# A change to a kernel

A Trainium2 kernel in raw Bass. Each change is traced through the code before it is run; then its result is given, and at the end why.

## The inputs

From the reference program:

~~~python
kernel_name = 'mk_gnn_resnorm_d1_gnn_r32_1f46d2'
_drawn_inputs = setup_inputs
def setup_inputs(seed: int=0):
    np.random.seed(seed)
    _w = jnp.asarray
    def _rec_inputs():
        import jax
        import jax.numpy as jnp
        _gk = jax.random.key(seed)
        x = -0.0003713 + 1 * jax.random.normal(jax.random.fold_in(_gk, 1), (50000, 128), jnp.float32)
        _s = jax.random.randint(jax.random.fold_in(_gk, 2), (25000,), 0, 50000, jnp.int32)
        _d = jax.random.randint(jax.random.fold_in(_gk, 3), (25000,), 0, 50000, jnp.int32)
        _loop = jnp.arange(50000, dtype=jnp.int32)
        src = jnp.concatenate([_s, _d, _loop])
        dst = jnp.concatenate([_d, _s, _loop])
        _o = jnp.argsort(dst, stable=True)
        src = src[_o]
        dst = dst[_o]
        return (x, src, dst)
    x, src, dst = _rec_inputs()
    def _L0_gnn_setup():
        import jax, jax.numpy as jnp
        import numpy as np
        NUM_NODES = 3125
        NUM_EDGES = 50000
        IN_DIM = 128
        OUT_DIM = 128
        key = jax.random.key(seed)
        k_x, k_e, k_ws, k_bs, k_wn, k_bn = jax.random.split(key, 6)
        bound = 1.0 / np.sqrt(IN_DIM)
        return {'x': jax.random.normal(k_x, (NUM_NODES, IN_DIM), dtype=jnp.float32), 'W_self': jax.random.uniform(k_ws, (OUT_DIM, IN_DIM), jnp.float32, -bound, bound), 'b_self': jax.random.uniform(k_bs, (OUT_DIM,), jnp.float32, -bound, bound), 'W_neigh': jax.random.uniform(k_wn, (OUT_DIM, IN_DIM), jnp.float32, -bound, bound), 'b_neigh': jax.random.uniform(k_bn, (OUT_DIM,), jnp.float32, -bound, bound), 'edge_index': jax.random.randint(k_e, (2, NUM_EDGES), 0, NUM_NODES, dtype=jnp.int64)}
    _L0_gnn_all = _L0_gnn_setup()
    _L0_gnn_in = {k: v for k, v in _L0_gnn_all.items() if k in ('W_self', 'b_self', 'W_neigh', 'b_neigh')}
    del _L0_gnn_all
    return {'x': x, 'src': src, 'dst': dst, 'L0_gnn_W_self': _L0_gnn_in['W_self'], 'L0_gnn_b_self': _L0_gnn_in['b_self'], 'L0_gnn_W_neigh': _L0_gnn_in['W_neigh'], 'L0_gnn_b_neigh': _L0_gnn_in['b_neigh']}
def setup_inputs(seed=0):
    import zlib
    import numpy as np
    out = dict(_drawn_inputs(seed))
    spreads = {}
    factors = {}
    for name, (base, spread) in spreads.items():
        noise = np.random.default_rng([zlib.crc32(name.encode()), seed]).standard_normal(out[name].shape)
        drawn = base * np.exp(spread * noise) if base else spread * noise
        out[name] = jnp.asarray(drawn.astype(out[name].dtype))
    for name, factor in factors.items():
        out[name] = (out[name] * factor).astype(out[name].dtype)
    return out
~~~

## The kernel

This version passes the check below. Parts that the changes do not touch are left out, as marked.

~~~python
import numpy as np
import concourse.bass as bass
from concourse import mybir
from contextlib import ExitStack
FP32 = mybir.dt.float32
BF16 = mybir.dt.bfloat16
INT32 = mybir.dt.int32
ALU = mybir.AluOpType
ACT = mybir.ActivationFunctionType
AXIS_X = mybir.AxisListType.X
P = 128
NODES, DIM, EDGES = 50000, 128, 100000
EPS = 1e-5
EDGE_ROWS = 125
EDGE_COLS = EDGES // EDGE_ROWS
BLOCK = 200
BLOCKS = EDGES // BLOCK
BLOCKS_PER_ROW = EDGE_COLS // BLOCK
TILES = -(-NODES // P)
LAST_ROWS = NODES - (TILES - 1) * P
PACKED = EDGES - NODES
CHUNKS = -(-PACKED // P)
COLUMNS = 4
SPREAD = 99
ENTRIES = SPREAD * COLUMNS
WINDOW = 312
SHIFT_BITS = 8
HIGH_BITS = -(1 << 16)
PAD = 400
NO_NODE = 65535
AT_ONCE = 2
TRIO = 3
TRIOS = -(-TILES // TRIO)
FIRST_TRIOS = SPREAD // TRIO
DEEP = 4
PARTS = 3
BIAS_ROWS = (TRIO + 1) * PARTS
SPAN = 192
PAIR = 2
LONGEST = WINDOW - P
LAP = 4096
MARGIN = SPAN
LAPS = -(-NODES // LAP)
DRIFT = 640
TIGHT_DRIFT = 384
END_DRIFT = 192
TIGHT_CHUNKS = 42
END_CHUNKS = 9
RING = 96
GATHER_SEMS = 8
SUM_BANKS = 4
LOAD = 8
GEN_EDGES = 125
GEN_STEPS = EDGES // GEN_EDGES
GEN_ROWS = 125
GEN_TILES = NODES // GEN_ROWS
ZERO_ROWS = 28
SUM_ROWS = 14 * P * ZERO_ROWS
def gnn_kernel(nc, x, src, dst, w_self, b_self, w_neigh, b_neigh, out):
    with ExitStack() as ctx:
        def sb(name, shape, dtype=FP32):
            return ctx.enter_context(nc.sbuf_tensor(name, shape, dtype))
        def sem(name):
            return ctx.enter_context(nc.semaphore(name))
        weights = build_constants(nc, sb, sem, w_self, b_self, w_neigh, b_neigh)
        with ExitStack() as fast:
            build_common_case(nc, fast, weights, x, src, dst, out)
        with ExitStack() as general:
            build_general_case(nc, general, weights, x, src, dst, out)
def drift_of(chunk):
    from_end = min(chunk, CHUNKS - chunk)
    return END_DRIFT if from_end <= END_CHUNKS else TIGHT_DRIFT if from_end <= TIGHT_CHUNKS else DRIFT
def chunks_starting_below(node):
    return 1 + max(c for c in range(CHUNKS) if P * c - drift_of(c) < node)
def whole_pairs(chunks):
    return min(CHUNKS, -(-chunks // PAIR) * PAIR)
def sums_needed(trio):
    return chunks_starting_below(P * TRIO * (trio + 1))
def sums_ahead(trio):
    return whole_pairs(sums_needed(min(trio, TRIOS - 1)) + PAIR)
def lap_joined_after(lap):
    return chunks_starting_below(lap * LAP)
def lap_read_by(lap):
    return min(TRIOS - 1, (lap * LAP + MARGIN - 1) // (P * TRIO))
def lap_reused_from(lap):
    return -(-((lap + 1) * LAP - DRIFT - SPAN + 1) // P)
class Constants:
    pass
def build_constants(nc, sb, sem, w_self, b_self, w_neigh, b_neigh):
# ... lines 90 to 106 left out
    k.bias_part = sb("bias_part", [1, 3, 2, DIM], BF16)
    k.bias = sb("bias", [BIAS_ROWS, TRIO, DIM], BF16)
    k.row0 = sb("row0", [P, P])
    k.is_row0 = sb("is_row0", [P, 1])
# ... lines 111 to 114 left out
def return_sems(k, sem):
    k.iotas = sem("iotas")
    k.weights_landed = sem("weights_landed")
    k.bn_landed = sem("bn_landed")
    k.consts_made = sem("consts_made")
    k.weights_turned = sem("weights_turned")
    k.weights_copied = sem("weights_copied")
    k.parts_made = sem("parts_made")
    k.parts_landed = sem("parts_landed")
def build_common_case(nc, ctx, k, x, src, dst, out):
    def sb(name, shape, dtype=FP32):
        return ctx.enter_context(nc.sbuf_tensor(name, shape, dtype))
    def sem(name):
        return ctx.enter_context(nc.semaphore(name))
    def scratch(name, shape, dtype):
        return nc.dram_tensor(name, shape, dtype, kind="Internal").ap()
# ... lines 131 to 158 left out
    dst_window = sb("dst_window", [SPREAD, COLUMNS, WINDOW + 1], INT32)
    tile_dst = sb("tile_dst", [SPREAD, COLUMNS, WINDOW + 1], INT32)
    words = [sb(f"words{i}", [SPREAD, AT_ONCE, WINDOW], INT32) for i in range(2)]
    flag = sb("flag", [SPREAD, AT_ONCE, WINDOW])
    moves = sb("moves", [SPREAD, AT_ONCE, WINDOW], INT32)
    first_dst = sb("first_dst", [SPREAD, COLUMNS])
    pair_field = sb("pair_field", [SPREAD, 2, COLUMNS, P], INT32)
    pair_value = sb("pair_value", [SPREAD, 2, COLUMNS, P])
    chunk_src = sb("chunk_src", [P, ENTRIES], INT32)
    chunk_dst = sb("chunk_dst", [P, ENTRIES])
    first_node = sb("first_node", [P, ENTRIES])
    local = sb("local", [P, ENTRIES])
    carry = sb("carry", [P, ENTRIES])
    offset_all = sb("offset_all", [1, ENTRIES], INT32)
    offsets = sb("offsets", [1, ENTRIES + LOAD], INT32)
    raw_at = sb("raw_at", [SPREAD, WINDOW])
    kept_in_tile = sb("kept_in_tile", [SPREAD, COLUMNS])
    degrees = sb("degrees", [SPREAD, COLUMNS, P], BF16)
    expected = sb("expected", [1, CHUNKS])
    gap = sb("gap", [1, CHUNKS])
    faults = sb("faults", [1, 8])
    unused = sb("unused", [1, CHUNKS])
    columns = sb("columns", [P, SPAN + 2])
    ring = sb("ring", [P, RING, DIM])
    x_in = [sb(f"x_in{i}", [P, TRIO, DIM]) for i in range(DEEP)]
    pick = [sb(f"pick{i}", [P, TRIO, SPAN + 2]) for i in range(DEEP)]
    sums_t = sb("sums_t", [P, LAP + MARGIN])
    x_t = [sb(f"x_t{i}", [P, TRIO, P]) for i in range(2)]
    degrees_t = [sb(f"degrees_t{i}", [BIAS_ROWS, P], BF16) for i in range(DEEP)]
    y = [sb(f"y{i}", [P, TRIO, DIM]) for i in range(DEEP)]
    stats = [sb(f"stats{i}", [P, TRIO, 6]) for i in range(DEEP)]
    mean_var = [sb(f"mean_var{i}", [P, TRIO, 2]) for i in range(DEEP)]
    std = [sb(f"std{i}", [P, TRIO]) for i in range(DEEP)]
    rstd = [sb(f"rstd{i}", [P, TRIO]) for i in range(DEEP)]
    minus_mean = [sb(f"minus_mean{i}", [P, TRIO]) for i in range(DEEP)]
    result = [sb(f"result{i}", [P, TRIO, DIM]) for i in range(DEEP)]
    bank = [ctx.enter_context(nc.psum_tensor(f"bank{i}", [P, 512], FP32)) for i in range(8)]
    sum_bank, xt_bank, h_bank, list_bank = bank[0:4], bank[4], bank[5:7], bank[7]
    ends_bank = bank[0:2]
    edges_landed = sem("edges_landed")
    next_landed = sem("next_landed")
    next_set = sem("next_set")
    pads_set = sem("pads_set")
    padded_stored = sem("padded_stored")
    ends_landed = sem("ends_landed")
    ends_known = sem("ends_known")
    ends_spread = sem("ends_spread")
    blocks_found = sem("blocks_found")
    block_landed = [sem(f"block_landed{i}") for i in range(2 * COLUMNS)]
    places_found = sem("places_found")
    window_landed = [sem(f"window_landed{i}") for i in range(COLUMNS)]
    tile_window_landed = [sem(f"tile_window_landed{i}") for i in range(COLUMNS)]
    fields_done = sem("fields_done")
    fields_turned = sem("fields_turned")
    chunks_known = sem("chunks_known")
    firsts_spread = sem("firsts_spread")
    offsets_known = sem("offsets_known")
    locals_known = sem("locals_known")
    degrees_done = sem("degrees_done")
    degrees_stored = sem("degrees_stored")
    dve_order = sem("dve_order")
    checks_done = sem("checks_done")
    checks_summed = sem("checks_summed")
    gathered = [sem(f"gathered{i}") for i in range(GATHER_SEMS)]
    sums_cleared = sem("sums_cleared")
    x_landed = [sem(f"x_landed{i}") for i in range(DEEP)]
    degrees_landed = [sem(f"degrees_landed{i}") for i in range(DEEP)]
    pick_built = sem("pick_built")
    chunks_summed = sem("chunks_summed")
    sums_placed = sem("sums_placed")
    laps_joined = sem("laps_joined")
    laps_cleared = sem("laps_cleared")
    xt_turned = sem("xt_turned")
    xt_copied = sem("xt_copied")
    h_done = sem("h_done")
    y_done = sem("y_done")
    stats_done = sem("stats_done")
    mean_var_done = sem("mean_var_done")
    std_done = sem("std_done")
    rstd_done = sem("rstd_done")
    norm_ready = sem("norm_ready")
    result_done = sem("result_done")
    stored = [sem(f"stored{i}") for i in range(DEEP)]
    def tiles_of(tau):
        return (1, LAST_ROWS) if tau == TRIOS - 1 else (TRIO, P)
    def chunks_of(tau):
        return range(tau * TRIO, min(tau * TRIO + TRIO, CHUNKS))
    def rows_of(dram, tau):
        tiles, rows = tiles_of(tau)
        first = tau * TRIO * P
        return dram[first:first + (tiles - 1) * P + rows, :].rearrange("(t p) d -> p t d", t=tiles)
    def gathers_upto(tau):
        return 16 * (TRIO * (tau // GATHER_SEMS) + len(chunks_of(tau)))
    joined_at = {(lap * LAP) // (P * TRIO): lap for lap in range(1, LAPS)}
    cleared_at = {lap_read_by(lap): lap for lap in range(LAPS - 1)}
    with nc.Block() as block_:
        @block_.sync
        def _(sp):
            sp.dma_start(end_dst[:], dst.rearrange("(b e) -> b e", e=BLOCK)[:, BLOCK - 1:BLOCK].rearrange("b o -> o b"),
                         allow_slow_non_contiguous=True).then_inc(ends_landed, 16)
            for padded, edges in ((dst_padded, dst), (src_padded, src)):
                sp.dma_start(padded[0:EDGES, :].rearrange("(p e) o -> p (e o)", p=EDGE_ROWS),
                             edges.rearrange("(p e) -> p e", p=EDGE_ROWS)).then_inc(padded_stored, 16)
            sp.wait_ge(pads_set, 2)
            for a, padded in enumerate((src_padded, dst_padded)):
                sp.dma_start(padded[EDGES:EDGES + PAD, :].rearrange("e o -> o e"), pads[:, a, :]).then_inc(padded_stored, 16)
            sp.dma_start(k.ws[:], w_self).then_inc(k.weights_landed, 16)
            sp.dma_start(k.wn[:], w_neigh).then_inc(k.weights_landed, 16)
            sp.dma_start(k.bs_row[:], b_self.rearrange("(a d) -> a d", a=1)).then_inc(k.weights_landed, 16)
            sp.dma_start(k.bn_row[:], b_neigh.rearrange("(a d) -> a d", a=1)).then_inc(k.weights_landed, 16)
            sp.dma_start(k.bn[:], b_neigh.rearrange("(a d) -> a d", a=1).partition_broadcast(P)).then_inc(k.bn_landed, 16)
            def load_x(tau):
                if tau >= DEEP:
                    sp.wait_ge(y_done, tau - DEEP + 1)
                sp.dma_start(x_in[tau % DEEP][0:tiles_of(tau)[1], 0:tiles_of(tau)[0], :], rows_of(x, tau)).then_inc(x_landed[tau % DEEP], 16)
            def load_degrees(tau):
                tiles, _ = tiles_of(tau)
                if tau >= DEEP:
                    sp.wait_ge(h_done, tau - DEEP + 1)
                sp.dma_start(degrees_t[tau % DEEP][0:tiles * PARTS, :],
                             degrees_dram[tau * TRIO * PARTS:(tau * TRIO + tiles) * PARTS, :]).then_inc(degrees_landed[tau % DEEP], 16)
            def store_degrees(part, j0, j1):
                sp.wait_ge(degrees_done, part)
                for j in range(j0, j1):
                    sp.dma_start(degrees_dram[j * SPREAD * PARTS:(j + 1) * SPREAD * PARTS, :].rearrange("(p a) n -> p a n", a=PARTS),
                                 degrees[:, j, :].unsqueeze(1).to_broadcast([SPREAD, PARTS, P])).then_inc(degrees_stored, 16)
                sp.wait_ge(degrees_stored, 16 * j1)
            def store(tau):
                tiles, rows = tiles_of(tau)
                sp.wait_ge(result_done, tau + 1)
                sp.dma_start(rows_of(out, tau), result[tau % DEEP][0:rows, 0:tiles, :]).then_inc(stored[tau % DEEP], 16)
            for tau in range(DEEP):
                load_x(tau)
            sp.dma_start(edge_src[:], src.rearrange("(p e) -> p e", p=EDGE_ROWS)).then_inc(edges_landed, 16)
            sp.dma_start(edge_dst[:, 0:EDGE_COLS], dst.rearrange("(p e) -> p e", p=EDGE_ROWS)).then_inc(edges_landed, 16)
            sp.wait_ge(next_set, 1)
            sp.dma_start(edge_dst[0:EDGE_ROWS - 1, EDGE_COLS:EDGE_COLS + 1],
                         dst.rearrange("(p e) -> p e", p=EDGE_ROWS)[1:EDGE_ROWS, 0:1],
                         allow_slow_non_contiguous=True).then_inc(next_landed, 16)
            sp.wait_ge(k.parts_made, 3)
            for q in range(TRIO):
                sp.dma_start(k.bias[q * PARTS:(q + 1) * PARTS, q, :], k.bias_part[:, :, 0, :]).then_inc(k.parts_landed, 16)
                sp.dma_start(k.bias[TRIO * PARTS:BIAS_ROWS, q, :], k.bias_part[:, :, 1, :]).then_inc(k.parts_landed, 16)
            store_degrees(1, 0, 1)
            for tau in range(DEEP):
# ... lines 304 to 317 left out
        def _(pool):
            def iota(out_, pattern, multiplier, base=0):
                return nc.gpsimd.iota(out_, pattern, base=base, channel_multiplier=multiplier, allow_small_or_imprecise_dtypes=True)
            iota(end_at[:], [[BLOCK, BLOCKS]], 0, BLOCK - 1).then_inc(k.iotas, 1)
            iota(limit[:], [[P * SPREAD, COLUMNS]], P).then_inc(k.iotas, 1)
            iota(k.column[:], [[1, P]], 0).then_inc(k.iotas, 1)
            iota(k.partition[:], [[1, 1]], 1).then_inc(k.iotas, 1)
            iota(raw_at[:], [[1, WINDOW]], 0).then_inc(k.iotas, 1)
            iota(columns[:], [[1, SPAN + 2]], 0).then_inc(k.iotas, 1)
            iota(expected[:], [[P, CHUNKS]], 0).then_inc(k.iotas, 1)
            nc.gpsimd.memset(sums_t[:, 0:MARGIN], 0.0).then_inc(sums_cleared, 1)
            nc.gpsimd.memset(sums_t[:, LAP:LAP + MARGIN], 0.0).then_inc(sums_cleared, 1)
            def load_blocks(a, js):
                for j in js:
                    nc.gpsimd.indirect_dma_start(dst_block[:, a, j, :], None, dst.rearrange("(b e) -> b e", e=BLOCK),
                                                 bass.IndirectOffsetOnAxis(ap=block_index[:, a, j:j + 1], axis=0)
                                                 ).then_inc(block_landed[a * COLUMNS + j], 16)
            def load_windows(js):
                for j in js:
                    for mine, padded in ((dst_window, dst_padded), (src_window, src_padded)):
                        nc.gpsimd.indirect_dma_start(mine[:, j, :], None, padded,
                                                     bass.IndirectOffsetOnAxis(ap=place_index[:, 0, j:j + 1], axis=0)
                                                     ).then_inc(window_landed[j], 16)
            def load_tile_windows(js):
                for j in js:
                    nc.gpsimd.indirect_dma_start(tile_dst[:, j, :], None, dst_padded,
                                                 bass.IndirectOffsetOnAxis(ap=place_index[:, 1, j:j + 1], axis=0)
                                                 ).then_inc(tile_window_landed[j], 16)
            pool.wait_ge(blocks_found, 1)
# ... lines 347 to 358 left out
            def gather(c):
                tau = c // TRIO
                if c % TRIO == 0 and tau >= GATHER_SEMS:
                    pool.wait_ge(gathered[tau % GATHER_SEMS], gathers_upto(tau - GATHER_SEMS))
                if c >= RING:
                    pool.wait_ge(chunks_summed, c - RING + 1)
                nc.gpsimd.indirect_dma_start(ring[:, c % RING, :], None, x,
                                             bass.IndirectOffsetOnAxis(ap=chunk_src[:, c:c + 1], axis=0)
                                             ).then_inc(gathered[tau % GATHER_SEMS], 16)
            pool.wait_ge(chunks_known, 1)
# ... lines 369 to 377 left out
        def _(dve):
            chain = [0]
            def link(ins):
                chain[0] += 1
                ins.then_inc(dve_order, 1)
                dve.wait_ge(dve_order, chain[0])
# ... lines 384 to 398 left out
            for i in range(DEEP):
                v.memset(degrees_t[i][:], 1.0)
            link(v.memset(k.bias[:], 0.0))
            def find_blocks(a, j0, j1):
                for j in range(j0, j1):
                    ins = v.tensor_scalar(below[j][:], ends_bank[a][0:SPREAD, 0:BLOCKS],
                                          limit[:, j:j + 1], 0.0, (ALU.is_le, ALU.is_lt)[a], ALU.add, accum_out=counts[:, a, j:j + 1])
                link(ins)
                link(v.tensor_scalar(block[:, a, j0:j1], counts[:, a, j0:j1], float(BLOCKS - 1), None, ALU.min))
                v.tensor_copy(block_index[:, a, j0:j1], block[:, a, j0:j1]).then_inc(blocks_found, 1)
            def find_rank_places(j0, j1):
                for j in range(j0, j1):
                    dve.wait_ge(block_landed[j], 16)
                v.tensor_tensor(dst_ahead[:, j0:j1, :], dst_block[:, 0, j0:j1, :],
                                raw_at[:, 0:BLOCK].unsqueeze(1).to_broadcast([SPREAD, j1 - j0, BLOCK]), ALU.subtract)
                link(v.scalar_tensor_tensor(rank_bound[:, j0:j1], block[:, 0, j0:j1], float(BLOCK), limit[:, j0:j1], ALU.mult, ALU.subtract))
                for j in range(j0, j1):
                    ins = v.tensor_scalar(below[j][:, 0:BLOCK], dst_ahead[:, j, :], rank_bound[:, j:j + 1], 0.0,
                                          ALU.is_ge, ALU.add, accum_out=in_block[:, 0, j:j + 1])
                link(ins)
                link(v.scalar_tensor_tensor(place[:, 0, j0:j1], block[:, 0, j0:j1], float(BLOCK), in_block[:, 0, j0:j1], ALU.mult, ALU.add))
                v.tensor_scalar(place_index[:, 0, j0:j1], place[:, 0, j0:j1], -1.0, None, ALU.add).then_inc(places_found, 1)
            def find_tile_places(j0, j1):
                for j in range(j0, j1):
                    dve.wait_ge(block_landed[COLUMNS + j], 16)
                    ins = v.tensor_scalar(below[j][:, 0:BLOCK], dst_block[:, 1, j, :], limit[:, j:j + 1], 0.0,
                                          ALU.is_lt, ALU.add, accum_out=in_block[:, 1, j:j + 1])
                link(ins)
                link(v.scalar_tensor_tensor(place[:, 1, j0:j1], block[:, 1, j0:j1], float(BLOCK), in_block[:, 1, j0:j1], ALU.mult, ALU.add))
                v.tensor_copy(place_index[:, 1, j0:j1], place[:, 1, j0:j1]).then_inc(places_found, 1)
# ... lines 429 to 435 left out
            def pack_start(j0, j1):
                js, at = slice(j0, j1), slice(0, j1 - j0)
                for j in range(j0, j1):
                    dve.wait_ge(window_landed[j], 32)
                v.tensor_tensor(flag[:, at, :], dst_window[:, js, 1:WINDOW + 1], dst_window[:, js, 0:WINDOW], ALU.is_equal)
                link(v.tensor_copy(first_dst[:, js], dst_window[:, js, 0]))
                for j in range(j0, j1):
                    ins = v.scalar_tensor_tensor(moves[:, j - j0, :], dst_window[:, j, 0:WINDOW], first_dst[:, j:j + 1], flag[:, j - j0, :],
                                                 ALU.subtract, ALU.mult)
                link(ins)
                link(v.scalar_tensor_tensor(words[1][:, at, :], src_window[:, js, :], 16, moves[:, at, :],
                                            ALU.logical_shift_left, ALU.bitwise_or))
            def shift_select(j0, j1, bit):
                js = slice(0, j1 - j0)
                step = 1 << bit
                old, new = 1 - bit % 2, bit % 2
                put = min(WINDOW, P + (1 << SHIFT_BITS) - 2 * step)
                read = min(WINDOW, put + step)
                link(v.tensor_scalar(moves[:, js, 0:read], words[old][:, js, 0:read], 31 - bit, 31,
                                     ALU.logical_shift_left, ALU.arith_shift_right))
                link(v.scalar_tensor_tensor(words[new][:, js, 0:put], moves[:, js, 0:put], -1, words[old][:, js, 0:put],
                                            ALU.bitwise_xor, ALU.bitwise_and))
            def shift_move(j0, j1, bit):
                js = slice(0, j1 - j0)
                step = 1 << bit
                old, new = 1 - bit % 2, bit % 2
                put = min(WINDOW, P + (1 << SHIFT_BITS) - 2 * step)
                read = min(WINDOW, put + step)
                link(v.copy_predicated(words[new][:, js, 0:read - step], moves[:, js, step:read], words[old][:, js, step:read]))
            def pack_bits(j0, j1, bits):
                for bit in bits:
                    shift_select(j0, j1, bit)
                    shift_move(j0, j1, bit)
            def pack_end(j0, j1):
                js, at = slice(j0, j1), slice(0, j1 - j0)
                final = words[1 - SHIFT_BITS % 2]
                v.tensor_scalar(pair_field[:, 0, js, :], final[:, at, 0:P], 16, None, ALU.logical_shift_right)
                link(v.tensor_scalar(pair_field[:, 1, js, :], final[:, at, 0:P], 0xFFFF, None, ALU.bitwise_and))
                for j in range(j0, j1):
                    v.tensor_scalar(pair_value[:, 1, j, :], pair_field[:, 1, j, :], first_dst[:, j:j + 1], None, ALU.add)
                v.tensor_copy(pair_value[:, 0, js, :], pair_field[:, 0, js, :]).then_inc(fields_done, 1)
            def degrees_start(j0, j1):
                js, at = slice(j0, j1), slice(0, j1 - j0)
                for j in range(j0, j1):
                    dve.wait_ge(tile_window_landed[j], 16)
                v.tensor_tensor(flag[:, at, :], tile_dst[:, js, 1:WINDOW + 1], tile_dst[:, js, 0:WINDOW], ALU.not_equal)
                for j in range(j0, j1):
                    ins = v.scalar_tensor_tensor(moves[:, j - j0, :], tile_dst[:, j, 0:WINDOW], limit[:, j:j + 1], raw_at[:], ALU.subtract, ALU.subtract)
                link(ins)
                link(v.scalar_tensor_tensor(words[1][:, at, :], moves[:, at, :], -1.0, flag[:, at, :], ALU.mult, ALU.mult))
            def degrees_bits(j0, j1, bits):
                pack_bits(j0, j1, bits)
            def degrees_end(j0, j1):
                js = slice(j0, j1)
                at = slice(0, j1 - j0)
                final = words[1 - SHIFT_BITS % 2]
                v.reduce_max(kept_in_tile[:, js], final[:, at, 0:P], AXIS_X)
                v.tensor_copy(degrees[:, js, 0:1], final[:, at, 0:1])
                link(v.tensor_tensor(degrees[:, js, 1:P], final[:, at, 1:P], final[:, at, 0:P - 1], ALU.subtract))
                dve.sem_inc(degrees_done, 1)
            def spread_lists(part, c0, c1):
                r0, r1 = max(c0 - 1, 0), c1 - 1
                dve.wait_ge(firsts_spread, part)
                link(v.tensor_copy(first_node[:, c0:c1], list_bank[:, 0:c1 - c0]))
                v.tensor_copy(offset_all[:, c0:c1], first_node[0:1, c0:c1])
                v.tensor_tensor(carry[:, r0:r1], chunk_dst[:, r0:r1], first_node[:, r0 + 1:r1 + 1], ALU.is_equal)
                link(v.tensor_tensor(local[:, c0:c1], chunk_dst[:, c0:c1], first_node[:, c0:c1], ALU.subtract))
                link(v.scalar_tensor_tensor(local[:, r0:r1], carry[:, r0:r1], float(SPAN), local[:, r0:r1], ALU.mult, ALU.max))
                v.tensor_scalar(offsets[:, c0:c1], offset_all[:, c0:c1], LAP - 1, None, ALU.bitwise_and).then_inc(offsets_known, 1)
            dve.wait_ge(k.weights_landed, 64)
# ... lines 506 to 516 left out
            def take_lists(part, j0, j1):
                c0, c1 = j0 * SPREAD, j1 * SPREAD
                dve.wait_ge(fields_turned, part)
                v.tensor_scalar(chunk_src[:, c0:c1], list_bank[:, 0:c1 - c0], float(NODES - 1), None, ALU.min).then_inc(chunks_known, 1)
                v.tensor_copy(chunk_dst[:, c0:c1], list_bank[:, c1 - c0:2 * (c1 - c0)]).then_inc(chunks_known, 1)
                dve.wait_ge(chunks_known, 2 * part)
# ... lines 523 to 530 left out
            def check_edges():
                dve.wait_ge(edges_landed, 32)
                dve.wait_ge(next_landed, 16)
                v.tensor_tensor(flag_a[:], edge_src[:], edge_dst[:, 0:EDGE_COLS], ALU.is_equal)
                link(v.tensor_tensor(flag_b[:], edge_dst[:, 1:EDGE_COLS + 1], edge_dst[:, 0:EDGE_COLS], ALU.not_equal))
                link(v.tensor_tensor(flag_b[:], flag_a[:], flag_b[:], ALU.mult))
                v.reduce_sum(checks[0:EDGE_ROWS, 2:3], flag_b[:], AXIS_X)
                link(v.tensor_tensor(flag_a[:], edge_dst[:, 1:EDGE_COLS + 1], edge_dst[:, 0:EDGE_COLS], ALU.is_lt))
                link(v.reduce_sum(checks[0:EDGE_ROWS, 0:1], flag_a[:], AXIS_X))
            def check():
                def count(column, values, bound, how):
                    link(v.tensor_scalar(unused[:, 0:values.shape[1]], values, float(bound), 0.0, how, ALU.add, accum_out=faults[:, column:column + 1]))
# ... lines 543 to 556 left out
            def conclude():
                dve.wait_ge(checks_summed, 1)
                link(v.tensor_copy(check_sums[:], list_bank[0:1, 0:4]))
                link(v.tensor_scalar(check_sums[:, 2:4], check_sums[:, 2:4], float(PACKED), None, ALU.not_equal))
                link(v.reduce_sum(check_all[:], check_sums[:], AXIS_X))
                link(v.tensor_scalar(k.needs_general[:], check_all[:], 0.0, None, ALU.is_gt))
            def build_picks(tau):
                if tau >= DEEP:
                    dve.wait_ge(chunks_summed, TRIO * (tau - DEEP + 1))
                for c in chunks_of(tau):
                    ins = v.tensor_scalar(pick[tau % DEEP][:, c % TRIO, :], columns[:], local[:, c:c + 1], None, ALU.is_equal)
                ins.then_inc(pick_built, 1)
            def residual(tau):
                b = tau % 2
                tiles, rows = tiles_of(tau)
                dve.wait_ge(h_done, tau + 1)
                if tau >= DEEP:
                    dve.wait_ge(result_done, tau - (DEEP - 1))
                v.scalar_tensor_tensor(y[tau % DEEP][0:rows, 0:tiles, :],
                                       h_bank[b][0:rows, 0:tiles * DIM].rearrange("p (q d) -> p q d", q=tiles), 0.0,
                                       x_in[tau % DEEP][0:rows, 0:tiles, :], ALU.max, ALU.add).then_inc(y_done, 1)
            def join_laps(lap):
                dve.wait_ge(sums_placed, lap_joined_after(lap))
                link(v.tensor_tensor(sums_t[:, 0:MARGIN], sums_t[:, 0:MARGIN], sums_t[:, LAP:LAP + MARGIN], ALU.add))
                v.memset(sums_t[:, LAP:LAP + MARGIN], 0.0).then_inc(laps_joined, 1)
            def clear_lap(lap):
                dve.wait_ge(h_done, lap_read_by(lap) + 1)
                v.memset(sums_t[:, 0:MARGIN], 0.0).then_inc(laps_cleared, 1)
            def statistics(tau):
                b = tau % DEEP
                tiles, rows = tiles_of(tau)
                dve.wait_ge(y_done, tau + 1)
                for q in range(tiles):
                    ins = v.bn_stats(stats[b][0:rows, q, :], y[b][0:rows, q, :])
                ins.then_inc(stats_done, 1)
            def aggregate(tau):
                b = tau % DEEP
                tiles, rows = tiles_of(tau)
                dve.wait_ge(stats_done, tau + 1)
                for q in range(tiles):
                    ins = v.bn_aggr(mean_var[b][0:rows, q, :], stats[b][0:rows, q, :])
                ins.then_inc(mean_var_done, 1)
            def invert(tau):
                b = tau % DEEP
                tiles, rows = tiles_of(tau)
                dve.wait_ge(std_done, tau + 1)
                v.reciprocal(rstd[b][0:rows, 0:tiles], std[b][0:rows, 0:tiles]).then_inc(rstd_done, 1)
            def scale_mean(tau):
                b = tau % DEEP
                tiles, rows = tiles_of(tau)
                dve.wait_ge(rstd_done, tau + 1)
                v.scalar_tensor_tensor(minus_mean[b][0:rows, 0:tiles], mean_var[b][0:rows, 0:tiles, 0], -1.0,
                                       rstd[b][0:rows, 0:tiles], ALU.mult, ALU.mult).then_inc(norm_ready, 1)
            def later_lists(t):
# ... lines 611 to 626 left out
                if t == 20:
                    pack_start(2, COLUMNS)
                if 21 <= t < 37 and t % 2:
                    shift_select(2, COLUMNS, (t - 21) // 2)
                if 21 <= t < 37 and t % 2 == 0:
                    shift_move(2, COLUMNS, (t - 21) // 2)
                if t == 37:
                    pack_end(2, COLUMNS)
                if t == 38:
                    degrees_start(2, COLUMNS)
                if t == 39:
                    take_lists(3, 2, COLUMNS)
                if 39 <= t < 55 and t % 2:
                    shift_select(2, COLUMNS, (t - 39) // 2)
                if 39 <= t < 55 and t % 2 == 0:
                    shift_move(2, COLUMNS, (t - 39) // 2)
                if t == 41:
                    spread_lists(3, 2 * SPREAD, ENTRIES)
                if t == 55:
                    degrees_end(2, COLUMNS)
                if t == 60:
                    check_edges()
                if t == 65:
                    check()
            build_picks(0)
            degrees_start(0, 1)
            degrees_bits(0, 1, range(0, 3))
            build_picks(1)
            degrees_bits(0, 1, range(3, 6))
            build_picks(2)
            degrees_bits(0, 1, range(6, SHIFT_BITS))
            degrees_end(0, 1)
            built = 3
            for t in range(TRIOS + 2):
                if 1 <= t <= TRIOS:
                    residual(t - 1)
                if t + 1 in joined_at:
                    join_laps(joined_at[t + 1])
                if t - 1 in cleared_at:
                    clear_lap(cleared_at[t - 1])
                while built * TRIO < sums_ahead(t + 1):
                    build_picks(built)
                    built += 1
                if 1 <= t <= TRIOS:
                    statistics(t - 1)
                if 2 <= t < TRIOS + 2:
                    invert(t - 2)
                if 1 <= t <= TRIOS:
                    aggregate(t - 1)
                if 2 <= t < TRIOS + 2:
                    scale_mean(t - 2)
                later_lists(t)
            conclude()
        @block_.tensor
        def _(pe):
            mm = nc.tensor.matmul
            for a in range(2):
                pe.wait_ge(ends_known, a + 1)
                mm(ends_bank[a][0:SPREAD, 0:BLOCKS], ones_row[0:1, 0:SPREAD], ends[:, a, :], start=True, stop=True).then_inc(ends_spread, 1)
            pe.wait_ge(k.consts_made, 2)
            for i, w in enumerate((k.ws, k.wn, k.wsum)):
                nc.tensor.transpose(bank[3 + i][:, 0:P], w[:], k.identity[:]).then_inc(k.weights_turned, 1)
            def turn_x(tau):
                tiles, rows = tiles_of(tau)
                pe.wait_ge(x_landed[tau % DEEP], 16 * (tau // DEEP + 1))
                if tau >= 1:
                    pe.wait_ge(xt_copied, tau)
                for q in range(tiles):
                    ins = nc.tensor.transpose(xt_bank[:, q * P:q * P + rows], x_in[tau % DEEP][0:rows, q, :], k.identity[0:rows, 0:rows])
                ins.then_inc(xt_turned, 1)
            def sum_chunk(c):
                tau = c // TRIO
                if c % TRIO == 0:
                    pe.wait_ge(pick_built, tau + 1)
                    pe.wait_ge(gathered[tau % GATHER_SEMS], gathers_upto(tau))
                frame = SPAN * (c % PAIR)
                into = sum_bank[c // PAIR % SUM_BANKS]
                carried = 1 - c % PAIR
                ins = mm(into[:, frame:frame + SPAN + carried], ring[:, c % RING, :], pick[tau % DEEP][:, c % TRIO, 0:SPAN + carried],
                         start=(c == 0), stop=True, skip_group_check=True)
                if c % PAIR == 1:
                    if c // PAIR + 1 >= SUM_BANKS:
                        pe.wait_ge(sums_placed, PAIR * (c // PAIR + 2 - SUM_BANKS))
                    ins = mm(sum_bank[(c // PAIR + 1) % SUM_BANKS][:, 0:1], ring[:, c % RING, :], carry[:, c:c + 1], start=True, stop=False, skip_group_check=True)
                ins.then_inc(chunks_summed, 1)
            def products(tau):
                b = tau % 2
                tiles, rows = tiles_of(tau)
                pe.wait_ge(degrees_landed[tau % DEEP], 16 * (tau // DEEP + 1))
                pe.wait_ge(xt_copied, tau + 1)
                if tau >= 2:
                    pe.wait_ge(y_done, tau - 1)
                pe.wait_ge(sums_placed, sums_needed(tau))
                if tau in joined_at:
                    pe.wait_ge(laps_joined, joined_at[tau])
                mm(h_bank[b][0:rows, 0:tiles * DIM], degrees_t[tau % DEEP][:, 0:rows], k.bias[:, 0:tiles, :], start=True, stop=False)
                for q in range(tiles):
                    h = h_bank[b][0:rows, q * DIM:q * DIM + DIM]
                    at = (tau * TRIO + q) * P % LAP
                    mm(h, x_t[b][:, q, 0:rows], k.wsum_t[:], start=False, stop=False)
                    ins = mm(h, sums_t[:, at:at + rows], k.wn_t[:], start=False, stop=(q == tiles - 1))
                ins.then_inc(h_done, 1)
            def turn_lists(part, j0, j1):
                pe.wait_ge(fields_done, part)
                for a in range(2):
                    for j in range(j0, j1):
                        at = (a * (j1 - j0) + j - j0) * SPREAD
                        ins = nc.tensor.transpose(list_bank[:, at:at + SPREAD], pair_value[:, a, j, :], k.identity[0:SPREAD, 0:SPREAD])
                ins.then_inc(fields_turned, 1)
            def spread_firsts(part, j0, j1):
                pe.wait_ge(chunks_known, 2 * part)
                mm(list_bank[:, 0:(j1 - j0) * SPREAD], k.row0[:], chunk_dst[:, j0 * SPREAD:j1 * SPREAD],
                   start=True, stop=True).then_inc(firsts_spread, 1)
            def later_lists(t):
                if t == 11:
                    turn_lists(2, 1, 2)
                if t == 13:
                    spread_firsts(2, 1, 2)
                if t == 39:
                    turn_lists(3, 2, COLUMNS)
                if t == 41:
                    spread_firsts(3, 2, COLUMNS)
            turn_lists(1, 0, 1)
            spread_firsts(1, 0, 1)
            pe.wait_ge(k.weights_copied, 3)
            pe.wait_ge(k.parts_landed, 16 * 2 * TRIO)
            turn_x(0)
            summed = 0
            for t in range(TRIOS):
                later_lists(t)
                while summed < sums_ahead(t):
                    sum_chunk(summed)
                    summed += 1
                if t + 1 < TRIOS:
                    turn_x(t + 1)
                products(t)
            pe.wait_ge(checks_done, 1)
            mm(list_bank[0:1, 0:4], k.ones[:, 0:1], checks[:], start=True, stop=True).then_inc(checks_summed, 1)
        @block_.scalar
        def _(act):
            for i, w_t in enumerate((k.ws_t, k.wn_t, k.wsum_t)):
                act.wait_ge(k.weights_turned, i + 1)
                nc.scalar.copy(w_t[:], bank[3 + i][:, 0:P]).then_inc(k.weights_copied, 1)
            held = []
            def load_offsets(c):
                while held:
                    act.free_register(held.pop())
                act.wait_ge(offsets_known, 1 + (c + LOAD > SPREAD) + (c + LOAD > 2 * SPREAD))
                held.extend(act.alloc_register(nc.get_next_instruction_name().replace("I-", "offset")) for _ in range(LOAD))
                act.load(held[:], offsets[:, c:c + LOAD])
            def place_sums(c):
                if c % LOAD == 0:
                    load_offsets(c)
                at = act.snap(held[c % LOAD], min_val=0, max_val=LAP - 1)
                if c % PAIR == 0:
                    act.wait_ge(chunks_summed, min(c + PAIR, CHUNKS))
                if c == 0:
                    act.wait_ge(sums_cleared, 2)
                else:
                    act.wait_ge(sums_placed, c)
                for lap in range(1, LAPS):
                    if c == lap_joined_after(lap):
                        act.wait_ge(laps_joined, lap)
                    if c == lap_reused_from(lap - 1):
                        act.wait_ge(laps_cleared, lap)
                free_of = (P * c + DRIFT + SPAN - 1 - LAP) // (P * TRIO)
                if free_of >= 0:
                    act.wait_ge(h_done, free_of + 1)
                frame = SPAN * (c % PAIR)
                nc.scalar.copy(sums_t[:, bass.ds(at, SPAN)], sum_bank[c // PAIR % SUM_BANKS][:, frame:frame + SPAN]).then_inc(sums_placed, 1)
            def copy_x_t(tau):
                b = tau % 2
                tiles, rows = tiles_of(tau)
                act.wait_ge(xt_turned, tau + 1)
                if tau >= 2:
                    act.wait_ge(h_done, tau - 1)
                nc.scalar.copy(x_t[b][:, 0:tiles, 0:rows],
                               xt_bank[:, 0:tiles * P].rearrange("p (q w) -> p q w", q=tiles)[:, :, 0:rows]
                               ).then_inc(xt_copied, 1)
            def deviation(tau):
                b = tau % DEEP
                tiles, rows = tiles_of(tau)
                act.wait_ge(mean_var_done, tau + 1)
                nc.scalar.activation(std[b][0:rows, 0:tiles], mean_var[b][0:rows, 0:tiles, 1], ACT.Sqrt,
                                     bias=k.eps[0:rows, 0:1], scale=1.0).then_inc(std_done, 1)
            def normalise(tau):
                b = tau % DEEP
                tiles, rows = tiles_of(tau)
                act.wait_ge(norm_ready, tau + 1)
                if tau >= DEEP:
                    act.wait_ge(stored[b], 16 * (tau // DEEP))
                for q in range(tiles):
                    ins = nc.scalar.activation(result[b][0:rows, q, :], y[b][0:rows, q, :], ACT.Identity,
                                               bias=minus_mean[b][0:rows, q:q + 1], scale=rstd[b][0:rows, q:q + 1])
                ins.then_inc(result_done, 1)
            copy_x_t(0)
            placed = 0
            for t in range(TRIOS + 3):
                while placed < sums_ahead(t):
                    place_sums(placed)
                    placed += 1
                if t + 1 < TRIOS:
                    copy_x_t(t + 1)
                if 2 <= t < TRIOS + 2:
                    deviation(t - 2)
                if t >= 3:
                    normalise(t - 3)
def build_general_case(nc, ctx, k, x, src, dst, out):
    ROW = DIM + 4
    def sb(name, shape, dtype=FP32):
        return ctx.enter_context(nc.sbuf_tensor(name, shape, dtype))
    def sem(name):
        return ctx.enter_context(nc.semaphore(name))
    sums_dram = nc.dram_tensor("sums_dram", (SUM_ROWS, ROW), FP32, kind="Internal").ap()
    zero_rows = sb("zero_rows", [P, ZERO_ROWS * ROW])
    bs = sb("bs", [P, DIM])
    dst_line = sb("dst_line", [GEN_EDGES, GEN_EDGES], INT32)
    dst_own = sb("dst_own", [GEN_EDGES, 1], INT32)
    src_own = sb("src_own", [GEN_EDGES, 1], INT32)
    dst_value = sb("dst_value", [GEN_EDGES, 1])
    spare_row = sb("spare_row", [GEN_EDGES, 1])
    earlier = sb("earlier", [GEN_EDGES, GEN_EDGES])
    same = sb("same", [GEN_EDGES, GEN_EDGES])
    same_earlier = sb("same_earlier", [GEN_EDGES, GEN_EDGES])
    repeats = sb("repeats", [GEN_EDGES, 1])
    is_repeat = sb("is_repeat", [GEN_EDGES, 1])
    to_spare = sb("to_spare", [GEN_EDGES, 1])
    moved = sb("moved", [GEN_EDGES, 1])
    target = sb("target", [GEN_EDGES, 1], INT32)
    rows = sb("rows", [GEN_EDGES, ROW])
    totals = sb("totals", [GEN_EDGES, ROW])
    x_rows = sb("x_rows", [GEN_ROWS, DIM])
    sum_rows = sb("sum_rows", [GEN_ROWS, ROW])
    x_turned = sb("x_turned", [P, 2, GEN_ROWS])
    biased = sb("biased", [GEN_ROWS, DIM])
    before_relu = sb("before_relu", [GEN_ROWS, DIM])
    y = sb("gen_y", [GEN_ROWS, DIM])
    stats = sb("gen_stats", [GEN_ROWS, 6])
    mean_var = sb("gen_mean_var", [GEN_ROWS, 2])
    std = sb("gen_std", [GEN_ROWS, 1])
    rstd = sb("gen_rstd", [GEN_ROWS, 1])
    result = sb("gen_result", [GEN_ROWS, DIM])
    totals_bank = ctx.enter_context(nc.psum_tensor("totals_bank", [P, 512], FP32))
    turn_bank = ctx.enter_context(nc.psum_tensor("turn_bank", [P, 512], FP32))
    h_bank = ctx.enter_context(nc.psum_tensor("gen_h_bank", [P, 512], FP32))
# ... lines 872 to 893 left out
    EDGE_LINKS = 9
    TILE_LINKS = 5
    def only_if_needed(engine, program):
        needed = engine.value_load(k.needs_general[0:1, 0:1], min_val=0, max_val=1)
        with engine.If(needed > 0):
            program(engine)
            engine.nop()
        with engine.Else():
            engine.nop()
        engine.nop()
    with nc.Block() as block:
        @block.sync
        def _(sp):
            def program(sp):
# ... lines 908 to 912 left out
                with sp.Fori(0, GEN_STEPS, 1) as s:
                    edges = bass.ds(s * GEN_EDGES, GEN_EDGES)
                    sp.dma_start(dst_line[:], dst[edges].rearrange("(a e) -> a e", a=1).partition_broadcast(GEN_EDGES)).then_inc(step_landed, 16)
                    sp.dma_start(dst_own[:], dst[edges].rearrange("(e a) -> e a", a=1)).then_inc(step_landed, 16)
# ... lines 917 to 919 left out
                with sp.Fori(0, GEN_TILES, 1) as n:
                    nodes = bass.ds(n * GEN_ROWS, GEN_ROWS)
                    sp.dma_start(x_rows[:], x[nodes, :]).then_inc(tile_landed, 16)
                    sp.dma_start(sum_rows[:], sums_dram[nodes, :]).then_inc(tile_landed, 16)
# ... lines 924 to 927 left out
        def _(pool):
            def program(pool):
                pool.wait_ge(zeroed, 16 * (SUM_ROWS // (P * ZERO_ROWS)))
                with pool.Fori(0, GEN_STEPS, 1) as s:
                    pool.wait_ge(step_landed, s * 48 + 48)
                    pool.sem_inc(rows_wanted, 1)
                    nc.gpsimd.indirect_dma_start(rows[:, 0:DIM], None, x,
                                                 bass.IndirectOffsetOnAxis(ap=src_own[:, 0:1], axis=0)).then_inc(rows_landed, 16)
                    pool.wait_ge(target_done, s + 1)
                    pool.wait_ge(totals_copied, s + 1)
                    pool.sem_inc(adds_wanted, 1)
                    nc.gpsimd.indirect_dma_start(sums_dram, bass.IndirectOffsetOnAxis(ap=target[:, 0:1], axis=0), totals[:], None,
                                                 compute_op=ALU.add).then_inc(added, 16)
            only_if_needed(pool, program)
# ... lines 942 to 953 left out
                    def link(ins):
                        links[0] += 1
                        ins.then_inc(order, 1)
                        dve.wait_ge(order, s * EDGE_LINKS + links[0])
# ... lines 958 to 976 left out
                    def link(ins):
                        links[0] += 1
                        ins.then_inc(order, 1)
                        dve.wait_ge(order, n * TILE_LINKS + (GEN_STEPS * EDGE_LINKS + links[0]))
# ... lines 981 to 992 left out
        @block.tensor
        def _(pe):
            def program(pe):
                mm = nc.tensor.matmul
                pe.wait_ge(zeros_set, 2)
                with pe.Fori(0, GEN_STEPS, 1) as s:
                    pe.wait_ge(same_done, s + 1)
                    pe.wait_ge(rows_landed, s * 16 + 16)
                    mm(totals_bank[0:GEN_EDGES, 0:ROW], same[:], rows[:], start=True, stop=True).then_inc(totals_done, 1)
                with pe.Fori(0, GEN_TILES, 1) as n:
                    pe.wait_ge(tile_landed, n * 32 + 32)
                    nc.tensor.transpose(turn_bank[:, 0:GEN_ROWS], x_rows[:], k.identity[0:GEN_ROWS, 0:GEN_ROWS])
                    nc.tensor.transpose(turn_bank[:, GEN_ROWS:2 * GEN_ROWS], sum_rows[:, 0:DIM],
                                        k.identity[0:GEN_ROWS, 0:GEN_ROWS]).then_inc(turned, 1)
                    pe.wait_ge(turned_copied, n + 1)
                    mm(h_bank[0:GEN_ROWS, 0:DIM], x_turned[:, 0, :], k.ws_t[:], start=True, stop=False)
                    mm(h_bank[0:GEN_ROWS, 0:DIM], x_turned[:, 1, :], k.wn_t[:], start=False, stop=True).then_inc(h_done, 1)
            only_if_needed(pe, program)
        @block.scalar
        def _(act):
            def program(act):
                with act.Fori(0, GEN_TILES, 1) as n:
                    act.wait_ge(turned, n + 1)
                    nc.scalar.copy(x_turned[:], turn_bank[:, 0:2 * GEN_ROWS].rearrange("p (a r) -> p a r", a=2)).then_inc(turned_copied, 1)
                    act.wait_ge(var_done, n + 1)
                    nc.scalar.activation(std[:], mean_var[:, 1:2], ACT.Sqrt, bias=k.eps[0:GEN_ROWS, 0:1], scale=1.0).then_inc(std_done, 1)
                    act.wait_ge(result_done, n + 1)
                    act.dma_start(out[bass.ds(n * GEN_ROWS, GEN_ROWS), :], result[:]).then_inc(stored, 16)
                act.wait_ge(stored, GEN_TILES * 16)
            only_if_needed(act, program)
INPUTS = ["x", "src", "dst", "L0_gnn_W_self", "L0_gnn_b_self", "L0_gnn_W_neigh", "L0_gnn_b_neigh"]
def kernel(**inputs):
    import concourse.bacc as bacc
    from concourse.bass_utils import run_bass_kernel_spmd
    nc = bacc.Bacc("TRN2", target_bir_lowering=False, num_devices=1)
    arrays, args = {}, []
    for name in INPUTS:
        a = np.ascontiguousarray(inputs[name])
        arrays[f"in_{name}"] = a
        args.append(nc.dram_tensor(f"in_{name}", a.shape, mybir.dt.from_np(a.dtype), kind="ExternalInput").ap())
    out = nc.dram_tensor("out", (NODES, DIM), FP32, kind="ExternalOutput").ap()
# ... lines 1034 to 1037 left out
~~~

## The check

Each version is built for the chip and then run in the instruction-level simulator with its race detector on. The run must end, and the outputs must be finite and agree with the reference within bounds. A version can fail by a data race, a semaphore race, a deadlock, NaN or inf, wrong values, a read of memory that it has not written, or a refusal by the build. The simulator fills memory that was never written with NaN and refuses most reads of bytes that still belong to an earlier tile.

## Change 1, to the kernel above

~~~diff
--- before.py
+++ after.py
@@ -226,6 +226,7 @@
     pick_built = sem("pick_built")
     chunks_summed = sem("chunks_summed")
     sums_placed = sem("sums_placed")
+    frames_copied = sem("frames_copied")
     laps_joined = sem("laps_joined")
     laps_cleared = sem("laps_cleared")
     xt_turned = sem("xt_turned")
@@ -701,13 +702,10 @@
                     pe.wait_ge(gathered[tau % GATHER_SEMS], gathers_upto(tau))
                 frame = SPAN * (c % PAIR)
                 into = sum_bank[c // PAIR % SUM_BANKS]
-                carried = 1 - c % PAIR
-                ins = mm(into[:, frame:frame + SPAN + carried], ring[:, c % RING, :], pick[tau % DEEP][:, c % TRIO, 0:SPAN + carried],
-                         start=(c == 0), stop=True, skip_group_check=True)
-                if c % PAIR == 1:
-                    if c // PAIR + 1 >= SUM_BANKS:
-                        pe.wait_ge(sums_placed, PAIR * (c // PAIR + 2 - SUM_BANKS))
-                    ins = mm(sum_bank[(c // PAIR + 1) % SUM_BANKS][:, 0:1], ring[:, c % RING, :], carry[:, c:c + 1], start=True, stop=False, skip_group_check=True)
+                if c % PAIR == 0 and c // PAIR >= SUM_BANKS - 1:
+                    pe.wait_ge(sums_placed, PAIR * (c // PAIR + 2 - SUM_BANKS))
+                ins = mm(into[:, frame:frame + SPAN + 1], ring[:, c % RING, :], pick[tau % DEEP][:, c % TRIO, 0:SPAN + 1],
+                         start=(c % PAIR == 0), stop=True, skip_group_check=True)
                 ins.then_inc(chunks_summed, 1)
             def products(tau):
                 b = tau % 2
@@ -793,7 +791,15 @@
                 if free_of >= 0:
                     act.wait_ge(h_done, free_of + 1)
                 frame = SPAN * (c % PAIR)
-                nc.scalar.copy(sums_t[:, bass.ds(at, SPAN)], sum_bank[c // PAIR % SUM_BANKS][:, frame:frame + SPAN]).then_inc(sums_placed, 1)
+                whole = sum_bank[c // PAIR % SUM_BANKS]
+                copied = nc.scalar.copy(sums_t[:, bass.ds(at, SPAN)], whole[:, frame:frame + SPAN])
+                if c > 0 and c % PAIR == 0:
+                    copied.then_inc(frames_copied, 1)
+                    act.wait_ge(frames_copied, c // PAIR)
+                    nc.scalar.activation(sums_t[:, bass.ds(at, 1)], sum_bank[(c // PAIR - 1) % SUM_BANKS][:, PAIR * SPAN:PAIR * SPAN + 1],
+                                         ACT.Identity, bias=sums_t[:, bass.ds(at, 1)], scale=1.0).then_inc(sums_placed, 1)
+                else:
+                    copied.then_inc(sums_placed, 1)
             def copy_x_t(tau):
                 b = tau % 2
                 tiles, rows = tiles_of(tau)
~~~

### Trace

1. The hunks in order.
   - Hunk 1 adds the semaphore `frames_copied`.
   - Hunk 2 (`sum_chunk`, PE) drops the one-column matmul with `carry` into the next bank. Each chunk now writes SPAN + 1 = 193 columns, `start` is set on every even c, and the `sums_placed` wait moves from odd c to even c with c // 2 >= 3.
   - Hunk 3 (`place_sums`, ACT) adds, for even c > 0, an `activation` after the frame copy. It reads column 384 of the previous pair's bank, takes `sums_t[at]` as bias and writes `sums_t[at]`. `sums_placed` then comes from that instruction, and `frames_copied` from the copy.

2. Shapes. The odd chunk has frame = 192 and writes 192:385 of a 512-column bank. `pick` has SPAN + 2 = 194 columns, so 0:193 exists, and `columns` covers 0..193. The moving operand is 193 wide, below 512. ACT reads [128, 1] fp32 from PSUM and writes fp32 SBUF. Both are in bounds.

3. Accumulation bits. Does an odd chunk add where it should and overwrite elsewhere? For pair 0, c=0 starts with `start=True`, clears the bits of bank 0 and writes columns 0..192. Then c=1 has `start=False` and writes 192..384: column 192 has its bit set and accumulates chunk 0's carry, while 193..384 have clear bits and are overwritten. The Trainium skill's PSUM page gives this rule: `first_mm` clears the whole bank's bits, and later matmuls decide by the bit. Pair 4 in bank 0 restarts with c=8, so stale column 384 has its bit cleared again before c=9. The last chunk, c=390 (CHUNKS = 391), is even and alone; its column 192 is unused.

4. Is column SPAN of `pick` the same selection as `carry[:, c]` for odd c? `spread_lists` sets `carry` where `chunk_dst` equals the next chunk's first node, and raises `local` there to 192. The pick compares `columns` with `local`, so column 192 selects those edges. Even chunks already relied on this.
   The delicate chunk is the last of a part, whose carry arrives only in the next part: 98 is even, but 197 is odd and newly relies on corrected `local`. Its pick is tau = 65. `build_picks(65)` runs when 195 < sums_ahead(t+1); in the middle sums_ahead(t) is about 3t + 10, so t is about 61. `spread_lists(3, ...)`, with r0 = 197, runs at t = 41 on the same DVE stream, and its `local` update is followed by `link`. The pick therefore sees 192.

5. The value in `sums_t`. Previously column 0 of an even frame already held the preceding odd chunk's carry. Now the copy puts the chunk's own sum there, and the activation computes 1.0 * column 384 + `sums_t[at]`. The pair index (c // 2 - 1) % 4 is right: c=2 reads bank 0, c=8 reads bank 3, c=390 reads bank 194 % 4 = 2. The total is the same, up to fp32 addition order.

6. Could PE overwrite column 384 before ACT has read it? While ACT handles c = 2p, `sums_placed` is 2p, because the even chunk increments only after the activation. PE starts pair q (q >= 3) after `sums_placed` >= 2(q - 2), so q <= p + 2. ACT uses banks p - 1 and p; PE can be at p + 1 or p + 2. Four consecutive pairs have four distinct banks, so neither a race nor a bank conflict arises. Example: pair 4 (bank 0) waits for 4 placed; bank 0's column 384 is read within place_sums(2), which makes the count 3. The old bound, 2 for that pair, would have been too small; the new one closes it.
   In the other direction, ACT's wait for `chunks_summed` >= c at the previous even c covers the odd matmul of the previous pair. Bank 3's first use at c=6 also follows `pe.wait_ge(k.weights_copied, 3)`.

7. Does the stricter wait deadlock? PE at even c waits for c - 4 placed. ACT's last chunk under that is c - 5, whose pair needs at most c - 4 chunks summed, and these precede c on PE. ACT can also be held by DVE.
   Start: sums_ahead(0) = 8; c=6 needs 2 placed, which needs chunks 0 and 1 only.
   Lap 1: `lap_joined_after(1)` is 35 with drift 384, and DVE joins at t = 9. PE at t = 9 sums to 36; its c=34 needs 30 placed, below 35. DVE at t = 9 needs h_done 9, from products(8), earlier on PE.
   Lap 3: the join waits for 101 at t = 31, PE sums to 104, and c=102 needs 98.
   Lap 12: the join waits for 386 at t = 127, PE sums to 388, and c=386 needs 382.
   For `free_of`, in the middle PE's needed chunk at step t is about 3t + 5, giving a trio near t - 7, long finished. No cycle forms.

8. ACT's own ordering. The activation reads and rewrites the column that the copy just wrote. The copy increments `frames_copied`; c=2 waits 1, c=4 waits 2, c=390 waits 195, so the count matches the even c > 0 exactly. The next chunk waits `act.wait_ge(sums_placed, c)`, met only after the activation. Each c yields one `sums_placed` increment, so PE and DVE thresholds keep their meaning, and products and joins cannot see the half-made column.

9. Other users. `chunks_summed` still gets one increment per chunk, now from the sum matmul itself, which frees ring and picks at the same count as before. `carry` remains written and read by DVE. `frames_copied`, raised only by ACT's copies, by 1 each, and waited for only by ACT, introduces no ambiguous wait.

10. Operand legality. Is a bias at a register-held offset accepted? `sums_t[:, bass.ds(at, 1)]` is [128, 1] fp32. The skill's ScalarE pages allow per-partition SBUF pointers as bias, and the output form with `bass.ds(at, SPAN)` is already in use. Whether the pointer's address may come from a register the Trainium skill does not say, and no other printed bias does so. This remains open and is the one build risk. `ACT.Identity` is otherwise used in `normalise`.

11. Weighing. No value, bank, count or cycle fault was found. The riskiest new access is ACT's late read of column 384 in the previous pair's bank; it is closed by `pe.wait_ge(sums_placed, PAIR * (c // PAIR + 2 - SUM_BANKS))`, now placed before the even matmul. The remaining doubt is a refusal of the register-addressed bias. The forecast is a pass.

Verdict before the run: it passes the check (chance of passing: 77 in 100).

### Result

The version passed the check. It also gave the right result on a Trainium2 chip.

## Why change 1 passed

A near version failed with a data race:

~~~text
RaceCondition: Single-core race (core 0)
READ(sums_t) without proper synchronization with prior op WRITE(sums_t) which is DVE instruction #1712, but this READ is only synchronized with DVE instructions through #1702.
Prior Instruction I-5330 : DVE TensorTensor wait:S[sums_placed]>=355 out=[dt.float32@sums_t_set:[[4288, 128], [1, 192]]] in=[dt.float32@sums_t_set:[[4288, 128], [1, 192]], dt.float32@sums_t_set+4096:[[4288, 128], [1, 192]]] op=AluOpType.add  update:S[dve_order]++1
[cut]
~~~

From that version to this one:

~~~diff
--- before.py
+++ after.py
@@ -227,5 +227,5 @@
     chunks_summed = sem("chunks_summed")
     sums_placed = sem("sums_placed")
-    carries_placed = sem("carries_placed")
+    frames_copied = sem("frames_copied")
     laps_joined = sem("laps_joined")
     laps_cleared = sem("laps_cleared")
@@ -793,11 +793,12 @@
                 frame = SPAN * (c % PAIR)
                 whole = sum_bank[c // PAIR % SUM_BANKS]
-                if c > 1 and c % PAIR == 1:
-                    act.wait_ge(carries_placed, c // PAIR)
-                nc.scalar.copy(sums_t[:, bass.ds(at, SPAN)], whole[:, frame:frame + SPAN]).then_inc(sums_placed, 1)
+                copied = nc.scalar.copy(sums_t[:, bass.ds(at, SPAN)], whole[:, frame:frame + SPAN])
                 if c > 0 and c % PAIR == 0:
-                    act.wait_ge(sums_placed, c + 1)
+                    copied.then_inc(frames_copied, 1)
+                    act.wait_ge(frames_copied, c // PAIR)
                     nc.scalar.activation(sums_t[:, bass.ds(at, 1)], sum_bank[(c // PAIR - 1) % SUM_BANKS][:, PAIR * SPAN:PAIR * SPAN + 1],
-                                         ACT.Identity, bias=sums_t[:, bass.ds(at, 1)], scale=1.0).then_inc(carries_placed, 1)
+                                         ACT.Identity, bias=sums_t[:, bass.ds(at, 1)], scale=1.0).then_inc(sums_placed, 1)
+                else:
+                    copied.then_inc(sums_placed, 1)
             def copy_x_t(tau):
                 b = tau % 2
~~~

The carry is added to `sums_t` by a second ACT instruction after the frame copy, so everything that waits on `sums_placed` could run between the two if the copy raised that count. In this version the count of an even chunk after chunk 0 comes from `activation(...).then_inc(sums_placed, 1)`, and the copy raises only `frames_copied`.

The near version raised `sums_placed` on the copy and `carries_placed` on the activation. Its message shows the DVE join I-5330 at `S[sums_placed]>=355`. `lap_joined_after(11)` is 355, so the last counted chunk is 354, an even one. There the copy alone met the wait. The join then read and wrote columns 0 to 191 while chunk 354's activation could still read its bias `sums_t[:, bass.ds(at, 1)]`; ACT waits for `laps_joined` 11 only at chunk 355. The message cuts off the reader, so that activation is the likely READ.

In the passing version 355 implies that activation is complete, and `act.wait_ge(frames_copied, c // PAIR)` orders it after its copy. The deciding rule comes from the code and the message: a count that releases another engine must be raised only once the last access it covers is complete. The PSUM page says that engine-attached updates fire on instruction completion. This version also gave the right result on the chip.

The trace in hindsight. Step 8 decided it: `sums_placed` is raised by the activation, so "products and joins cannot see the half-made column". That is exactly the access the near version left open. Step 6 closes the bank reuse, with 4 placed for pair 4 against the old 2, and step 7's join thresholds 35, 101 and 386 recount correctly. Step 11 ranked the PSUM column as riskiest, while the near version failed on `sums_t`, which step 8 had already closed. The open doubt of step 10, a bias at a register-held address, is settled for this case: the build took it and the chip result was right.

To carry over. When one write to a shared buffer is split into a copy and a follow-up read-modify-write on the same engine, check that the semaphore releasing other engines is raised only once the follow-up is complete, and that a wait or an explicit drain orders the follow-up behind the copy.
